# A change to a kernel

A Trainium2 kernel in raw Bass. Each change is traced through the code before it is run; then its result is given, and at the end why.

## The inputs

From the reference program:

~~~python
kernel_name = 'mk_perceiver_d1_seqx_r2_65d08a'
~~~

The reference program's inputs, by name, type and shape:

~~~text
x: float32 [16, 64, 512]
ctx_1024: float32 [16, 1601, 512]
L0_xattn_Wq: float32 [512, 512]
L0_xattn_bq: float32 [512]
L0_xattn_Wk: float32 [512, 512]
L0_xattn_bk: float32 [512]
L0_xattn_Wv: float32 [512, 512]
L0_xattn_bv: float32 [512]
L0_attn_Wq: float32 [64, 512]
L0_attn_Wk: float32 [64, 512]
L0_attn_Wphi: float32 [64]
L0_attn_Wy_w: float32 [512, 512]
L0_attn_Wy_b: float32 [512]
L0_attn_We_w: float32 [512, 64]
L0_attn_We_b: float32 [512]
L0_ffn_gate_weight: float32 [8, 512]
L0_ffn_e_score_correction_bias: float32 [8]
L0_ffn_gate_proj: float32 [8, 256, 512]
L0_ffn_up_proj: float32 [8, 256, 512]
L0_ffn_down_proj: float32 [8, 512, 256]
~~~

## The kernel

This version passes the check below. Parts that the changes do not touch are left out, as marked.

~~~python
from contextlib import ExitStack
import concourse.bass as bass
from concourse import mybir
F32 = mybir.dt.float32
F32R = mybir.dt.float32r
I32 = mybir.dt.int32
ALU = mybir.AluOpType
ACT = mybir.ActivationFunctionType
AX = mybir.AxisListType
ds = bass.ds
LN_EPS = 1e-5
EPS_RHO = 1e-8
# ... lines 13 to 15 left out
P = 128
def perceiver_kernel(nc, x, ctx, ctx_t, wq, bq, wk, bk, wv_t, bv, wqk_t, wphi, wy_t, wy_b, we_t, we_b,
# ... lines 18 to 21 left out
    E, _, I2 = gu_t.shape
    I = I2 // 2
    KD = D // P
    NP = B * SQ // P
# ... lines 26 to 29 left out
    TAIL = SK - (NT - 1) * P
    GROUPS = [(0, 4), (4, 7), (7, 10), (10, 13)]
    RING = 10
# ... lines 33 to 39 stand in the diff
    STRIP = P // 4
    STAGE = ((0, 8), (8, 20))
    WHOLE = (5, 8)
# ... lines 43 to 50 left out
    FIRST_B = LOADS.index(STAGE[1][0])
    NGU, NDN = 8, 7
# ... lines 53 to 63 left out
    with ExitStack() as stack:
        base = (nc.sbuf_base + 63) // 64 * 64
        cursor = [base]
        def place(name, shape, dt=F32, at=None):
            n = 4
            for s in shape[1:]:
                n *= s
            where = cursor[0] if at is None else at
            if at is None:
                cursor[0] += (n + 31) // 32 * 32
            return nc.alloc_sbuf_tensor_at(name, shape, dt, offset=where)
# ... lines 75 to 131 left out
        gu_hi = [place(f"gu_hi{j}", [P, KD, I2], F32R, at=at_plane + 8192 * j) for j in range(2)]
        gu_lo = [place(f"gu_lo{j}", [P, KD, I2], F32R, at=at) for j, at in enumerate(
                 [at_keys, at_keys + 8192, at_vals, at_vals + 8192, at_vals + 16384] + [at_proj + 8192 * j for j in (1, 2, 3)])]
        xt_hi = [place("xt_hi0", [P, KD, P], F32R, at=at_vals + 32768), place("xt_hi1", [P, KD, P], F32R, at=at_proj)]
# ... lines 136 to 147 left out
        h_sb = place("h_sb", [P, I], at=at_probs + 1024)
        ht = [place(f"ht{j}", [P, I // P, P], at=at_probs + 2048 + 1024 * j) for j in range(2)]
        beat = place("beat", [P, 4, E, E], at=at_probs + 4096)
# ... lines 151 to 157 stand in the diff
        x3t_probs = place("x3t3", [P, KD, P], at=at_probs_t)
        o_sb = [place(f"o_sb{j}", [P, D], at=at_probs_t + 2048 * j) for j in range(2)]
        at_x_in = cursor[0]
# ... lines 161 to 166 left out
        xt_lo = [nt_lo, nt_hi]
# ... lines 168 to 173 left out
        mask = place("mask", [P, 2, NP, E])
        small = {"score": place("score", [P, NP * E])}
# ... lines 176 to 207 left out
        small["masked0"] = place("masked0", [P, 4 * E])
        for name, n in (("ones", 2), ("bq_c", KD), ("bk_c", KD), ("kbias", KD), ("cq", NP), ("c0", 1), ("phi_c", 1),
                        ("low_rows", 16), ("minus_low", 1), ("eps_ln", 1), ("eps_rho", 1), ("mx", NCH), ("mx1", 1), ("smax", 1), ("ebias", 1),
                        ("sums", NCH), ("ssum", 1), ("rinv", 1), ("st3", 6 * NP), ("mv3", 2 * NP), ("sd3", NP), ("rs3", NP), ("st1", 6 * NP), ("mv1", 2 * NP), ("sd1", NP),
                        ("rs1", NP), ("st2", 6), ("mv2", 2), ("sd2", 1), ("rs2", 1), ("mx16", 8), ("den", 1),
                        ("den1", 1), ("rden", 1)):
# ... lines 214 to 220 stand in the diff
        gate_sb = place("gate_sb", [P, KD, E])
        row_i = place("row_i", [P, NTILE], I32)
        token_i = place("token_i", [P, NTILE], I32)
        expert_i = place("expert_i", [P, len(LOADS)], I32)
        w12 = place("w12", [P, 2 * NP])
        last_grid = place("last_grid", [P, 2 * NP, 4], at=at_probs + 4096)
# ... lines 227 to 233 stand in the diff
        assert at_late[0] <= late_end, at_late[0] - late_end
        assert cursor[0] <= nc.sbuf_usable_end, cursor[0]
        ps = stack.enter_context(nc.psum_tensor("ps", [P, 8, 512], F32))
        TRA, TRB, OUT, ACC = 4, 5, 6, 7
        def sem(name):
            return stack.enter_context(nc.semaphore(name))
# ... lines 240 to 246 left out
        gu_in = [sem(f"gu_in{j}") for j in range(NGU)]
# ... lines 248 to 256 left out
        pool_const, bk_rep_ok, phi_ok, bwe_ok, vec_const = (sem("pool_const"), sem("bk_rep_ok"), sem("phi_ok"),
# ... lines 258 to 278 left out
            sem("z_ok"), sem("relu_ok"), sem("root_ok"), sem("s16_mm"), sem("s16_max"),
            sem("s16_sub"), sem("s16_exp"), sem("ex_hi_ok"), sem("ex_parts_ok"))
# ... lines 281 to 287 stand in the diff
            sem("logit_mm"), sem("score_ok"), sem("gate_step"), sem("picked_ok"), sem("count_mm"),
            sem("counts_ok"), sem("expert_ok"), sem("w12_ok"), sem("restored"))
        xt_tr, gu_mm, silu_ok, h_ok, h_tr, ht_ok, down_mm, o_ok, y_ok = (
            sem("xt_tr"), sem("gu_mm"), sem("silu_ok"), sem("h_ok"), sem("h_tr"),
# ... lines 292 to 294 left out
        GU, XT, HT, O = 0, 1, 2, 3
        COUNT_BANK = (XT, ACC)
        LOGIT_BANK = (OUT, GU, TRB)
        IDS_BANK = (GU, OUT)
        SPREAD = [ACC, 1, 2, 3]
        SIXTH_SPREAD = [0, 1, 2, 3]
        X3_BANK = [ACC, TRB, ACC, TRA, GU, XT, ACC, TRA]
# ... lines 302 to 339 left out
        def _(sp):
# ... lines 341 to 407 left out
            def load_gu(n, e):
                if n >= NGU:
                    sp.wait_ge(gu_mm, LOADS[n - NGU] + 1)
# ... lines 411 to 416 left out
                sp.dma_start(gu_raw[n % NGU][:], gu_t[ds(e, 1)].rearrange("e (p k) n -> p (e k) n", p=P)
                             ).then_inc(gu_in[n % NGU], 16)
# ... lines 419 to 433 left out
            def store_rows(t):
                sp.wait_ge(y_ok, SUM_ORDER.index(t) + 1)
# ... lines 436 to 477 left out
        def _(pool):
            pool.memset(ident[:], 0.0).then_inc(pool_const, 1)
            pool.memset(sel_f[:], 0.0).then_inc(pool_const, 1)
            pool.memset(ex_t[:], 0.0).then_inc(pool_const, 1)
            pool.memset(ew_t[:], 0.0).then_inc(pool_const, 1)
            pool.memset(phi_sel[:], 0.0).then_inc(pool_const, 1)
            pool.memset(small["before"][:], 1.0).then_inc(pool_const, 1)
            pool.memset(small["low_rows"][:], 0.0).then_inc(pool_const, 1)
            pool.wait_ge(pool_const, 7)
            pool.affine_select(out=ident[:], in_=ident[:], compare_op=ALU.not_equal, fill=1.0, base=0,
                               pattern=[[-1, P]], channel_multiplier=1).then_inc(pool_const, 1)
            bf = small["before"][:, :].rearrange("p (e f) -> p e f", e=E)
            pool.affine_select(out=bf, in_=bf, compare_op=ALU.is_gt, fill=0.0, base=0,
                               pattern=[[1, E], [-1, E]], channel_multiplier=0).then_inc(pool_const, 1)
            for low in range(2):
                if low:
                    pool.wait_ge(pool_const, 11)
                for b in range(BP):
                    v = sel_f[:, :, b * A:(b + 1) * A].rearrange("p (g j) a -> p g j a", j=4)
                    pool.affine_select(out=v, in_=v, compare_op=ALU.not_equal, fill=1.0, base=-b - LOW * low,
                                       pattern=[[-2, 2], [-32, 4], [0, A]], channel_multiplier=1
                                       ).then_inc(pool_const, 1)
            v = small["low_rows"][:, :].rearrange("p (j r) -> p j r", j=4)
            pool.affine_select(out=v, in_=v, compare_op=ALU.not_equal, fill=-1.0, base=-LOW,
                               pattern=[[-32, 4], [-1, 4]], channel_multiplier=1).then_inc(pool_const, 1)
# ... lines 503 to 511 stand in the diff
                if not (isinstance(p, int) and p == 0):
                    wait_apart(pool, scored, p * NCH)
# ... lines 514 to 524 left out
            pool.iota(small["iota_p"][:], [[1, HALF]], base=0, channel_multiplier=0,
                      allow_small_or_imprecise_dtypes=True).then_inc(plan_const, 1)
            pool.iota(small["half_at"][:], [[HALF, 24]], base=0, channel_multiplier=0,
                      allow_small_or_imprecise_dtypes=True).then_inc(plan_const, 1)
            pool.iota(small["chunk_at"][:], [[P, E + 1]], base=0, channel_multiplier=0,
                      allow_small_or_imprecise_dtypes=True).then_inc(plan_const, 1)
            pool.iota(small["dump_at"][:], [[HALF, 2 * NTILE]], base=DUMP, channel_multiplier=1,
                      allow_small_or_imprecise_dtypes=True).then_inc(plan_const, 1)
            for g in range(2):
                pool.iota(small[f"token_id{g}"][:], [[NP * P, 2], [P, NP]], base=-DUMP - P * STAGE[g][0], channel_multiplier=1,
                          allow_small_or_imprecise_dtypes=True).then_inc(plan_const, 1)
            wanted = small["wanted"][:, :].rearrange("p (n s) -> p n s", s=2)
            for g in range(2):
                first, tiles, whole = (0, FIRST_B)[g], STAGE[g][1] - STAGE[g][0], WHOLE[g]
                pool.iota(wanted[:, first:first + whole, 0], [[1, whole]], base=0, channel_multiplier=0,
                          allow_small_or_imprecise_dtypes=True).then_inc(plan_const, 1)
                pool.iota(wanted[:, first:first + whole, 1], [[-2, whole]], base=2 * tiles - 1, channel_multiplier=0,
                          allow_small_or_imprecise_dtypes=True).then_inc(plan_const, 1)
                split = 2 * (tiles - whole)
                pool.iota(wanted[:, first + whole:first + whole + split, 0].rearrange("p (n s) -> p n s", s=2),
                          [[1, tiles - whole], [0, 2]], base=whole, channel_multiplier=0,
                          allow_small_or_imprecise_dtypes=True).then_inc(plan_const, 1)
                pool.iota(wanted[:, first + whole:first + whole + split, 1], [[-1, split]], base=split - 1, channel_multiplier=0,
                          allow_small_or_imprecise_dtypes=True).then_inc(plan_const, 1)
# ... lines 549 to 569 left out
            pool.iota(token_no[:], [[1, NP * P]], base=0, channel_multiplier=0,
                      allow_small_or_imprecise_dtypes=True).then_inc(plan_const, 1)
# ... lines 572 to 595 left out
        def _(act):
            for k in range(KD):
                act.dma_start(wk_sb[:, k, :], wk[k * P:(k + 1) * P, :]).then_inc(wqk_in[k], 16)
                if k == 0:
                    act.dma_start(small["bq_c"][:], bq).then_inc(bias_in, 16)
                    act.dma_start(small["bk_c"][:], bk).then_inc(bias_in, 16)
# ... lines 602 to 604 left out
            act.dma_start(small["gbias"][:], gate_bias.partition_broadcast(P)).then_inc(small_in, 16)
# ... lines 606 to 611 left out
            def root_of_var(out_ap, var_ap, done):
                act.activation(out_ap, var_ap, ACT.Sqrt, bias=small["eps_ln"][:, 0:1]).then_inc(done, 1)
# ... lines 614 to 637 left out
            act.wait_ge(pool_const, POOL_CONSTS)
# ... lines 639 to 666 left out
            def root_half(p, h):
# ... lines 668 to 672 left out
                act.activation(v, v, ACT.Sqrt, bias=small["eps_rho"][:, 0:1]).then_inc(root_ok, 1)
# ... lines 674 to 680 left out
            def exp_pairwise(p):
                act.wait_ge(s16_sub, p + 1)
                act.activation(ex[:], ex[:], ACT.Exp).then_inc(s16_exp, 1)
                act.wait_ge(s16_exp, p + 1)
                act.copy(ex_hi[:], ex[:]).then_inc(ex_hi_ok, 1)
# ... lines 686 to 704 left out
            def copy_x(i):
                act.wait_ge(xt_tr, i + 1)
                if i == 0:
                    act.wait_ge(pv_done, NP * 4)
                if i == 1:
                    act.wait_ge(vproj, NP)
                if i >= 2:
                    act.wait_ge(gu_mm, i - 1)
                into = xt_hi if i in PARTED else xt_f
                act.copy(into[i % 2][:], ps[:, XT, :].rearrange("p (k n) -> p k n", k=KD)).then_inc(xt_f_ok, 1)
            def high_gu(i):
                n = loads_of(i)[0]
                act.wait_ge(gu_in[n % NGU], 16 * (n // NGU + 1))
                act.wait_ge(gu_mm, i - 1)
                for h in range(2):
                    k = slice(2 * h, 2 * h + 2)
                    act.copy(gu_hi[i % 2][:, k, :], gu_raw[n % NGU][:, k, :]).then_inc(wsplit_hi, 1)
            def silu(i):
                act.wait_ge(gu_mm, i + 1)
                if i:
                    act.wait_ge(h_ok, i)
                act.activation(silu_sb[:], ps[:, GU, 0:I], ACT.Silu).then_inc(silu_ok, 1)
            def copy_ht(i):
                act.wait_ge(h_tr, i + 1)
                if i >= 2:
                    act.wait_ge(down_mm, i - 1)
                act.copy(ht[i % 2][:], ps[:, HT, 0:I].rearrange("p (n q) -> p n q", q=P)).then_inc(ht_ok, 1)
            def evict_o(i):
                act.wait_ge(down_mm, i + 1)
                if i >= 2:
                    act.wait_ge(o_out[i % 2], 16 * (i // 2))
                act.copy(o_sb[i % 2][:], ps[:, O, :]).then_inc(o_ok, 1)
# ... lines 737 to 777 left out
            exp_pairwise(6)
            copy_o_t(7)
            root2(7)
            copy_norm_t(7)
            copy_vy(7)
# ... lines 783 to 815 stand in the diff
            silu(6)
# ... lines 817 to 824 stand in the diff
            evict_o(7)
            high_gu(9)
            for i in range(8, NTILE):
                silu(i)
                if i + 1 < NTILE:
                    copy_x(i + 1)
                if 8 < i < NTILE - 1:
                    evict_o(i - 1)
                copy_ht(i)
# ... lines 834 to 842 left out
        def _(dve):
# ... lines 844 to 862 left out
            def apply1(h):
# ... lines 864 to 867 left out
                for t in range(4 * h, 4 * h + 4):
                    dve.tensor_scalar(rows3[:, t, :], rows3[:, t, :], sm["mv1"][:, 2 * t:2 * t + 1],
                                      sm["rs1"][:, t:t + 1], ALU.subtract, ALU.mult).then_inc(ln1_ok, 1)
# ... lines 871 to 874 left out
            def low_x1(t):
# ... lines 876 to 878 left out
                dve.tensor_tensor(lo[:, :, at], ps[:, OUT + t % 2, :].rearrange("p (k n) -> p k n", k=KD),
                                  hi[:, :, at].bitcast(F32), ALU.subtract).then_inc(turned_lo, 1)
# ... lines 881 to 914 left out
            dve.tensor_tensor(wv_lo[:], wv_raw[:], wv_hi[:].bitcast(F32), ALU.subtract).then_inc(wsplit_lo, 1)
            dve.wait_ge(wsplit_hi, 2)
            dve.tensor_tensor(wy_lo[:], wy_raw[:], wy_hi[:].bitcast(F32), ALU.subtract).then_inc(wsplit_lo, 1)
            dve.wait_ge(small_in, 16 * 10)
            dve.wait_ge(pool_const, POOL_CONSTS)
            dve.reduce_sum(sm["minus_low"][:], sm["low_rows"][:], AX.X).then_inc(vec_const, 1)
# ... lines 921 to 928 left out
            def chunk_max(p, c):
                dve.wait_ge(scored, p * NCH + c + 1)
                dve.reduce_max(sm["mx"][:, c:c + 1], ps[:, c, 0:width(c)], AX.X).then_inc(max_step, 1)
            def row_max(p):
                dve.wait_ge(max_step, p * 6 + 4)
                dve.reduce_max(sm["mx1"][:], sm["mx"][:], AX.X).then_inc(max_step, 1)
# ... lines 935 to 948 left out
            def finish_pair(p):
# ... lines 950 to 958 left out
                dve.bn_stats(sm["st3"][:, ds(p * 6, 6)], row(p)).then_inc(st3_ok, 1)
            def low_norm_t(p):
                dve.wait_ge(n_hi, p + 1)
                dve.tensor_tensor(nt_lo[:], ps[:, TRA, :].rearrange("p (k n) -> p k n", k=KD),
                                  nt_hi[:].bitcast(F32), ALU.subtract).then_inc(n_lo, 1)
# ... lines 964 to 990 left out
            def copy_probs_t(p, groups):
                for g in groups:
                    lo, hi = GROUPS[g]
# ... lines 994 to 1004 stand in the diff
            def low_o_t(p):
                dve.wait_ge(o_hi, p + 1)
                dve.tensor_tensor(nt_lo[:], ps[:, TRA, :].rearrange("p (k n) -> p k n", k=KD),
                                  nt_hi[:].bitcast(F32), ALU.subtract).then_inc(o_lo, 1)
            def pairwise_softmax(p):
                dve.wait_ge(s16_mm, p + 1)
                v = ps[:, TRB, :].rearrange("p (i j) -> p i j", j=SQ)
                dve.reduce_max(sm["mx16"][:], v, AX.X).then_inc(s16_max, 1)
                dve.wait_ge(s16_max, p + 1)
                dve.tensor_tensor(ex[:, :].rearrange("p (i j) -> p i j", j=SQ), v,
                                  sm["mx16"][:, :].unsqueeze(2).to_broadcast([P, 8, SQ]), ALU.subtract
# ... lines 1016 to 1046 left out
            def products(p, lo, hi):
                for c in range(lo, hi):
                    dve.wait_ge(spread, p * NC8 + c + 1)
                    v = plane[:, c * 512:(c + 1) * 512]
                    dve.scalar_tensor_tensor(out=v, in0=v, scalar=-ROOT_EPS_RHO, in1=ps[:, spread_bank(p, c), :],
                                             op0=ALU.add, op1=ALU.mult).then_inc(prod, 1)
            def sum_products(p, half):
                dve.wait_ge(prod, p * NC8 + (half + 1) * NC8 // 2)
                h = SQ // 2
                dve.reduce_sum(ew[:, half * h:(half + 1) * h],
                               plane[:, half * h * SQ:(half + 1) * h * SQ].rearrange("p (i j) -> p i j", j=SQ),
                               AX.X).then_inc(ew_red, 1)
# ... lines 1059 to 1063 left out
            def stats3(lo, hi):
                dve.wait_ge(st3_ok, hi)
# ... lines 1066 to 1071 left out
            def apply3(t):
                dve.wait_ge(x2_ok, t + 1)
                dve.tensor_scalar(rows3[:, t, :], rows3[:, t, :], sm["mv3"][:, 2 * t:2 * t + 1],
                                  sm["rs3"][:, t:t + 1], ALU.subtract, ALU.mult).then_inc(ln3_ok, 1)
# ... lines 1076 to 1082 left out
            def link(ins):
                ins.then_inc(gate_step, 1)
                steps[0] += 1
                dve.wait_ge(gate_step, steps[0])
# ... lines 1087 to 1100 left out
            def pick_groups(g):
# ... lines 1102 to 1110 left out
                dve.wait_ge(pool_const, GATE_CONSTS)
                link(dve.tensor_tensor(sm[f"choice{s}"][:, 0:n].rearrange("p (t e) -> p t e", e=E), score,
                                       sm["gbias"][:, :].unsqueeze(1).to_broadcast([P, T, E]), ALU.add))
# ... lines 1114 to 1117 left out
                link(dve.tensor_tensor(masked[:, 0:n].rearrange("p (t e) -> p t e", e=2), pairs_of,
                                       sm[f"gmask{s}"][:, 0:T * G].unsqueeze(2).to_broadcast([P, T * G, 2]), ALU.mult))
            def pick_experts(g):
                lo, hi = SETS[g]
                n = (hi - lo) * E
                s = min(g, 1)
                picked = sm["picked"][:, lo * E:hi * E]
                if g == 0:
# ... lines 1126 to 1146 stand in the diff
                sums = sm["base_m"][:, :].rearrange("p (s e f) -> p s e f", s=2, e=E)
                parts = sm["parts"][:, :].rearrange("p (s e) -> p s e", s=2)
                link(dve.tensor_tensor(sums, parts.unsqueeze(2).to_broadcast([P, 2, E, E]),
                                       sm["before"][:, :].rearrange("p (e f) -> p e f", e=E).unsqueeze(1).to_broadcast([P, 2, E, E]),
                                       ALU.mult))
                link(dve.reduce_sum(sm["base"][:, :].rearrange("p (s e) -> p s e", s=2), sums, AX.X))
            def start_slots(g, T):
# ... lines 1154 to 1157 left out
                dve.tensor_tensor(sm["after"][:], sm["base"][:, 0:E], sm["parts"][:, 0:E], ALU.add)
                dve.tensor_scalar(sm["top"][:], sm["base"][:, E:2 * E], -float(HALF), float(HALF * (n - 1)), ALU.mult, ALU.add)
                dve.scalar_tensor_tensor(out=single, in0=sm["parts"][:, 0:E].unsqueeze(1).to_broadcast([P, T, E]),
                                         scalar=float(P), in1=pos, op0=ALU.mult, op1=ALU.is_le)
                link(dve.scalar_tensor_tensor(out=slot_e, in0=sm["base"][:, 0:E].unsqueeze(1).to_broadcast([P, T, E]),
                                              scalar=float(P), in1=pos, op0=ALU.mult, op1=ALU.add))
# ... lines 1164 to 1169 left out
            def experts(g):
                lo, hi = ((0, FIRST_B), (FIRST_B, len(LOADS)))[g]
                m = hi - lo
                started = sm["started"][:, 0:m * 2 * E].rearrange("p (n s e) -> p n s e", s=2, e=E)
                if g == 0:
                    link(dve.tensor_scalar(sm["base"][:, E:2 * E], sm["base"][:, E:2 * E], sm["room"][:, 0:1], None, ALU.min))
                base = sm["base"][:, :].rearrange("p (s e) -> p s e", s=2)
                wanted = sm["wanted"][:, :].rearrange("p (n s) -> p n s", s=2)[:, lo:hi, :]
                link(dve.tensor_tensor(started, base.unsqueeze(1).to_broadcast([P, m, 2, E]),
                                       wanted.unsqueeze(3).to_broadcast([P, m, 2, E]), ALU.is_le))
                link(dve.reduce_sum(sm["expert_f"][:, 0:m], sm["started"][:, 0:m * 2 * E].rearrange("p (n s) -> p n s", s=2 * E),
                                    AX.X))
                link(dve.tensor_scalar(sm["expert_n"][:, 0:m], sm["expert_f"][:, 0:m], -1.0, None, ALU.add))
                dve.tensor_scalar(expert_i[:, lo:hi], sm["expert_n"][:, 0:m], E - 1, None, ALU.bitwise_and).then_inc(expert_ok, 1)
            def by_token(g, name):
                return sm[name][:, :].rearrange("p (w t) -> p w t", w=2)[:, :, 0:(NA, NP)[g]]
# ... lines 1186 to 1191 stand in the diff
                dve.tensor_tensor(by_token(g, "value"), by_token(g, f"token_id{g}"), by_token(g, "slot"), ALU.subtract)
                link(dve.tensor_copy(by_token(g, "slot_i"), by_token(g, "slot")))
                link(dve.tensor_scalar(by_token(g, "within"), by_token(g, "slot_i"), HALF - 1, None, ALU.bitwise_and))
                for t in range(0, T, 2) if g == 0 else (NA,):
                    ins = dve.tensor_tensor(one_hot[:, :, t:t + 2, :],
                                            sm["iota_p"][:, :].unsqueeze(1).unsqueeze(1).to_broadcast([P, 2, 2, HALF]),
                                            by_token(g, "within")[:, :, t:t + 2].unsqueeze(3).to_broadcast([P, 2, 2, HALF]), ALU.is_equal)
                ins.then_inc(one_hot_ok, 1)
            def mark_grid(g):
                T = (NA, NP)[g]
                n = 2 * (STAGE[g][1] - STAGE[g][0])
                link(dve.tensor_tensor(by_token(g, "start_of"), by_token(g, "slot"), by_token(g, "within"), ALU.subtract))
                grid = sm["grid"][:, 0:2 * T * n].rearrange("p (w t i) -> p w t i", w=2, i=n)
                spot = sm["spot"][:, 0:2 * T * n].rearrange("p (w t i) -> p w t i", w=2, i=n)
                for w in range(2):
                    ins = dve.tensor_tensor(spot[:, w], sm["half_at"][:, 0:n].unsqueeze(1).to_broadcast([P, T, n]),
                                            by_token(g, "start_of")[:, w].unsqueeze(2).to_broadcast([P, T, n]), ALU.is_equal)
# ... lines 1209 to 1259 left out
            def plan_rest():
# ... lines 1261 to 1263 left out
                dve.tensor_tensor(sm["pos"][:, NA * E:(NP + 1) * E].rearrange("p (t e) -> p t e", e=E),
                                  ps[:, COUNT_BANK[1], 0:3 * E].rearrange("p (t e) -> p t e", e=E),
                                  sm["shift"][:, :].unsqueeze(1).to_broadcast([P, 3, E]), ALU.add).then_inc(counts_ok, 1)
# ... lines 1267 to 1277 left out
            def take_ids(g):
                lo, hi = STAGE[g]
                dump = sm["dump_at"][:, :].rearrange("p (i h) -> p i h", h=2)
                dve.wait_ge(ids_mm, g + 1)
                for h in range(2):
                    ins = dve.tensor_tensor(row_i[h * HALF:(h + 1) * HALF, lo:hi],
                                            ps[0:HALF, IDS_BANK[g], 0:2 * (hi - lo)].rearrange("p (i h) -> p i h", h=2)[:, :, h],
                                            dump[0:HALF, lo:hi, h], ALU.add)
                link(ins)
                dve.tensor_scalar(token_i[:, lo:hi], row_i[:, lo:hi], NP * P - 1, None, ALU.bitwise_and).then_inc(ids_ok, 1)
            def weigh():
# ... lines 1289 to 1293 left out
                link(dve.scalar_tensor_tensor(out=sm["wsum"][:], in0=sm["s12"][:, 0:NP], scalar=EPS_TOPK,
                                              in1=sm["s12"][:, NP:2 * NP], op0=ALU.add, op1=ALU.add))
                link(dve.reciprocal(sm["winv"][:], sm["wsum"][:]))
                dve.tensor_tensor(w12[:, :].rearrange("p (w t) -> p w t", w=2),
                                  sm["s12"][:, :].rearrange("p (w t) -> p w t", w=2),
                                  sm["winv"][:, :].unsqueeze(1).to_broadcast([P, 2, NP]), ALU.mult).then_inc(w12_ok, 1)
            def gated(i):
                dve.wait_ge(silu_ok, i + 1)
                if i:
                    dve.wait_ge(h_tr, i)
                dve.tensor_tensor(h_sb[:], silu_sb[:], ps[:, GU, I:2 * I], ALU.mult).then_inc(h_ok, 1)
            def low_gu(i):
                n = loads_of(i)[0]
                for h in range(2):
                    k = slice(2 * h, 2 * h + 2)
                    dve.wait_ge(wsplit_hi, 2 + parted_done(i - 1, 2) + h + 1)
                    dve.tensor_tensor(gu_lo[n % NGU][:, k, :], gu_raw[n % NGU][:, k, :], gu_hi[i % 2][:, k, :].bitcast(F32),
                                      ALU.subtract).then_inc(wsplit_lo, 1)
            def low_x(i):
                dve.wait_ge(xt_f_ok, i + 1)
                dve.wait_ge(gu_mm, i - 1)
                dve.tensor_tensor(xt_lo[i % 2][:], ps[:, XT, :].rearrange("p (k n) -> p k n", k=KD),
                                  xt_hi[i % 2][:].bitcast(F32), ALU.subtract).then_inc(turned_lo, 1)
            def prepare_last():
# ... lines 1318 to 1329 left out
                for j in range(2):
                    dve.tensor_scalar(hits[j][:], token_no[:], last_token[:, j:j + 1], None, ALU.is_equal).then_inc(last_ok, 1)
# ... lines 1332 to 1338 left out
            def weigh_late(j):
# ... lines 1340 to 1343 left out
                dve.scalar_tensor_tensor(out=late_lo[j][:], in0=ps[:, O, :], scalar=row_w[:, j:j + 1],
                                         in1=late_hi[j][:].bitcast(F32), op0=ALU.mult, op1=ALU.subtract).then_inc(o_ok, 1)
# ... lines 1346 to 1354 left out
            def add_sums(t):
                dve.wait_ge(down_mm, NTILE + SUM_ORDER.index(t) + 1)
                if t in DVE_PICKS:
                    dve.wait_ge(restored, NP + 2 * DVE_PICKS.index(t) + 2)
                if t in POOL_PICKS:
                    dve.wait_ge(x_added, NP + 2 * POOL_PICKS.index(t) + 2)
                r = rows3[:, t, :]
                dve.tensor_tensor(r, ps[:, SUM_BANK[t], :], r, ALU.add).then_inc(y_ok, 1)
            def both(t, pairwise, ending):
# ... lines 1364 to 1401 left out
                    parts_of_ex(t - 1)
                if pairwise:
# ... lines 1404 to 1409 stand in the diff
                    products(t - 1, 4, 6)
                low_o_t(t)
                if pairwise:
                    products(t - 1, 6, NC8)
# ... lines 1414 to 1443 left out
            relu_half(6, 1)
            pick_experts(0)
# ... lines 1446 to 1514 stand in the diff
                gated(i)
                if i + 1 in PARTED:
# ... lines 1517 to 1538 left out
        def _(pe):
# ... lines 1540 to 1576 left out
            pe.wait_ge(pool_const, POOL_CONSTS)
# ... lines 1578 to 1603 left out
            def scores(p, chunks):
                if 0 in chunks:
                    pe.wait_ge(q_ready, p + 1)
                for c in chunks:
# ... lines 1608 to 1614 left out
                    else:
                        pe.wait_ge(prod, p * NC8 - 2 * NC8 + c + 5)
# ... lines 1617 to 1622 left out
            def first_part(p):
                pe.wait_ge(ex_t_ok, p + 1)
                if last_pair(p):
                    pe.wait_ge(prod, NP * NC8)
                pe.matmul(ps[:, TRB, 0:2], ex_t[:], small["ones"][:], start=True, stop=True).then_inc(den_mm, 1)
                if not (isinstance(p, int) and p == NP - 1):
                    pe.wait_ge(attended_ok, p + 2)
                pe.wait_ge(vy_ok, p + 1)
                pe.matmul(ps[:, OUT, :], ex_t[:], vy[:], start=True, stop=False)
# ... lines 1632 to 1652 left out
            def values_y(p, lo, hi):
                if lo == 0:
                    pe.wait_ge(n_lo, p + 1)
                    pe.wait_ge(x1_ok, p + 1)
                    if isinstance(p, int) and p == NP - 3:
                        pe.wait_ge(x3_f, 3)
                    if isinstance(p, int) and p == 0:
                        pe.wait_ge(wsplit_lo, 2)
                for k in range(lo, hi):
                    ins = split3(pe, ps[:, ACC, :], nt_hi[:, k, :], nt_lo[:, k, :], wy_hi[:, k, :], wy_lo[:, k, :],
                                 k == 0, k == KD - 1)
                if hi == KD:
                    ins.then_inc(vy_mm, 1)
# ... lines 1666 to 1711 left out
            def pairwise_scores(p):
                if isinstance(p, int) and p == 0:
                    pe.wait_ge(phi_ok, 8)
                if not (isinstance(p, int) and p == NP - 1):
                    pe.wait_ge(pt_act, p * 2 + 4)
                for c in range(NC8):
                    if c % 4 == 0:
                        pe.wait_ge(root_ok, p * 2 + c // 4 + 1)
                    j = c % 4
                    ins = pe.matmul(ps[32 * j:32 * j + 32, TRB, :], phi_sel[:, c // 4, :],
                                    plane[:, c * 512:(c + 1) * 512], start=(c < 4), stop=(c >= 4))
                ins.then_inc(s16_mm, 1)
            def project(p):
# ... lines 1725 to 1727 left out
                else:
                    pe.wait_ge(vy_ok, p)
                    if not last_pair(p):
                        pe.wait_ge(prod, p * NC8 - NC8 + 5)
# ... lines 1732 to 1738 left out
            def turn_ex(p):
                pe.wait_ge(s16_exp, p + 1)
                for m in range(4):
                    ins = pe.transpose(ps[:, TRB, m * P:(m + 1) * P], ex[:, m * P:(m + 1) * P], ident[:])
                ins.then_inc(ex_tr, 1)
            def spread_ex(p, lo, hi):
                if lo == 0:
                    pe.wait_ge(ex_parts_ok, p + 1)
                    if last_pair(p):
                        pe.wait_ge(vy_ok, NP)
                        pe.wait_ge(x2_ok, NP - 1)
                        pe.wait_ge(ex_t_ok, NP)
                    else:
                        pe.wait_ge(vy_ok, p + 1)
                        pe.wait_ge(exp_done, p * NCH + 2 * NCH)
                if isinstance(p, int) and p == 0:
                    pe.wait_ge(sel_ok, 1)
                if isinstance(p, int) and p == NP - 2:
                    pe.wait_ge(counts_ok, 1)
                    if lo >= 4:
                        pe.wait_ge(ids_ok, 1)
                for c in range(lo, hi):
                    if c >= 4:
                        pe.wait_ge(prod, p * NC8 + c - 4 + 1)
                    strip = slice(c % 4 * STRIP, (c % 4 + 1) * STRIP)
                    pe.matmul(ps[:, spread_bank(p, c), :], sel[strip, c, :], ex_parts[strip, :], start=True, stop=True
                              ).then_inc(spread, 1)
            def turn_x3(t):
                pe.wait_ge(ln3_ok, t + 1)
                free, count = {0: (x1_ok, NP - 2), 1: (den_ok, 2 * NP - 6), 2: (x3_f, 1), 3: (n_lo, NP - 2),
                               4: (exp_done, NP * NCH), 5: (exp_done, NP * NCH), 6: (prod, NP * NC8), 7: (prod, NP * NC8)}[t]
                pe.wait_ge(free, count)
# ... lines 1771 to 1786 left out
            def count(g):
                lo, hi = ((0, NA), (NA, NP))[g]
                T = hi - lo
                picked = small["picked"][:, lo * E:(hi + 1) * E]
                pe.wait_ge(picked_ok, g + 2)
                pe.wait_ge(x3_f, (NA, NP - 1)[g])
                pe.matmul(ps[:, COUNT_BANK[g], 0:(T + 1) * E], lower[:], picked, start=True, stop=False)
                for t in range(T):
                    ins = pe.matmul(ps[:, COUNT_BANK[g], (t + 1) * E:(T + 1) * E].rearrange(
                                        "p (u e) -> p u e", e=E), ones_sq[:],
                                    picked[:, t * E:(t + 1) * E].unsqueeze(1).to_broadcast([P, T - t, E]),
                                    start=False, stop=(t == T - 1))
                ins.then_inc(count_mm, 1)
            def ids(g):
                T = (NA, NP)[g]
                n = 2 * (STAGE[g][1] - STAGE[g][0])
                pe.wait_ge(one_hot_ok, g + 1)
                pe.wait_ge(grid_ok, g + 1)
                if g == 0:
                    pe.wait_ge(score_ok, 2)
                    pe.wait_ge(prod, (NP - 2) * NC8 + 1)
                else:
                    pe.wait_ge(tmp_ok, NP)
                grid = small["grid"][:, 0:2 * T * n].rearrange("p (n i) -> p n i", i=n)
                for t in range(T):
                    for w in range(2):
                        ins = pe.matmul(ps[0:HALF, IDS_BANK[g], 0:n], one_hot[:, w, t, :], grid[:, w * T + t, :],
                                        start=(t == 0 and w == 0), stop=(t == T - 1 and w == 1))
                ins.then_inc(ids_mm, 1)
            def turn_x(i):
                pe.wait_ge(xg_in[i % 4], 16 * (i // 4 + 1))
                if i == 0:
                    pe.wait_ge(prod, (NP - 2) * NC8 + 6)
                else:
                    pe.wait_ge(xt_f_ok, i)
                if i - 1 in PARTED:
                    pe.wait_ge(turned_lo, NP + parted_done(i - 1))
                for k in range(KD):
# ... lines 1825 to 1831 stand in the diff
                    pe.wait_ge(gu_in[n % NGU], 16 * (n // NGU + 1))
                if i:
                    pe.wait_ge(h_ok, i)
# ... lines 1835 to 1859 stand in the diff
                    pe.wait_ge(ht_ok, i)
                else:
                    pe.wait_ge(prod, NP * NC8 - NC8)
                for n in range(2):
                    ins = pe.transpose(ps[:, HT, n * P:(n + 1) * P],
                                       h_sb[:, :].rearrange("p (q n) -> p n q", n=2)[:, n, :], ident[:])
                ins.then_inc(h_tr, 1)
            def down(i):
                pe.wait_ge(ht_ok, i + 1)
                loads = loads_of(i)
                for n in loads:
                    pe.wait_ge(dn_in[n % NDN], 16 * (n // NDN + 1))
                if i:
                    pe.wait_ge(o_ok, i)
                rows_each = P // len(loads)
                for k in range(I // P):
                    for j, n in enumerate(loads):
                        at = slice(j * rows_each, (j + 1) * rows_each)
                        ins = pe.matmul(ps[at, O, :], ht[i % 2][:, k, at], dn_raw[n % NDN][:, k, :], start=(k == 0),
                                        stop=(k == I // P - 1))
                ins.then_inc(down_mm, 1)
# ... lines 1881 to 1937 left out
            values_y(6, 0, KD)
# ... lines 1939 to 1946 left out
            pairwise_scores(6)
            attend(7, 2)
            turn_ex(6)
            attend(7, 3, (GROUPS[3][0], GROUPS[3][0] + 1))
            count(0)
            spread_ex(6, 0, 4)
            attend(7, 3, (GROUPS[3][0] + 1, NT))
# ... lines 1954 to 1964 stand in the diff
            turn_h(0)
            gate_up(1)
# ... lines 1967 to 2006 stand in the diff
            down(7)
            def weights_of_rows():
# ... lines 2009 to 2090 left out
~~~

## The check

Each version is built for the chip and then run in the instruction-level simulator with its race detector on. The run must end, and the outputs must be finite and agree with the reference within bounds. A version can fail by a data race, a semaphore race, a deadlock, NaN or inf, wrong values, a read of memory that it has not written, or a refusal by the build. The simulator fills memory that was never written with NaN and refuses most reads of bytes that still belong to an earlier tile. The race detector takes semaphore waits and drains, with what follows from them, as order. Queue order serves between TensorE's matmuls and transposes, except in the row-tile case below; on another engine it does not order a compute instruction's write after an earlier compute instruction's read, whatever the distance. It also counts as data races, when nothing orders them, two engines on one PSUM bank and 32-partition quadrant, reads included; two matmuls from different row tiles of one tiling mode into one bank and quadrant; and two Pool instructions in which different Q7 cores both read or both write the same 16 partitions, the cores being counted from each operand's start partition. A wait on an engine's compute instruction covers its earlier compute instructions. Most reads of SBUF or PSUM bytes last written under another tensor's name are refused, padding included.

## Change 1, to the kernel above

~~~diff
--- before.py
+++ after.py
@@ -33,7 +33,7 @@
     NC8 = SQ * SQ // 512
     LOW = 8
     POOL_CONSTS = 14
-    GATE_CONSTS = POOL_CONSTS + 5
+    GATE_CONSTS = POOL_CONSTS + 4
     SETS = ((0, 4), (4, 6), (6, 8))
     NA = 6
     HALF = P // 2
@@ -151,7 +151,7 @@
         tie = place("tie", [P, 4, E, E], at=at_probs + 5120)
         early = {}
         for j, (name, n) in enumerate((("choice0", 4 * E), ("kept0", 4 * E), ("rank0", 4 * E), ("grp0", 4 * E // 2),
-                                       ("grank0", 4 * E // 2), ("gmask0", 4 * E // 2), ("index0", 4 * E), ("higher0", 4))):
+                                       ("grank0", 4 * E // 2), ("gmask0", 4 * E // 2))):
             early[name] = place(name, [P, n], at=at_probs + 128 * j)
         at_probs_t = cursor[0]
         probs_t = place("probs_t", [P, NT, P])
@@ -214,7 +214,6 @@
             small[name] = place(name, [P, n])
         small["gbias"] = place("gbias", [P, E])
         small["before"] = place("before", [P, E * E])
-        small["expert_no"] = place("expert_no", [P, E])
         small["picked"] = place("picked", [P, (NP + 1) * E])
         lower = place("lower", [P, P])
         ones_sq = place("ones_sq", [P, P])
@@ -227,7 +226,7 @@
         row_w = place("row_w", [P, 2], at=at_probs + 4096 + 256)
         last_token = place("last_token", [P, 2], at=at_probs + 4096 + 288)
         for name, n in (("choice1", 2 * E), ("grp1", E), ("grank1", E), ("gmask1", E), ("kept1", 2 * E), ("rank1", 2 * E),
-                        ("index1", 2 * E), ("higher1", 2), ("s12", 2 * NP), ("wsum", NP), ("winv", NP),
+                        ("s12", 2 * NP), ("wsum", NP), ("winv", NP),
                         ("score_m", 2 * NP * E)):
             small[name] = place(name, [P, n], at=at_late[0])
             at_late[0] += (n * 4 + 31) // 32 * 32
@@ -281,7 +280,7 @@
         ex_tr, ex_t_ok, spread, prod, ew_red, ew_ok, den_mm, den_ok, rden_ok, part_mm, tmp_ok, x2_ok = (
             sem("ex_tr"), sem("ex_t_ok"), sem("spread"), sem("prod"), sem("ew_red"), sem("ew_ok"), sem("den_mm"),
             sem("den_ok"), sem("rden_ok"), sem("part_mm"), sem("tmp_ok"), sem("x2_ok"))
-        st3_ok = sem("st3_ok")
+        st3_ok, mask_ok = sem("st3_ok"), sem("mask_ok")
         ln3_stat, ln3_sd, ln3_rs, ln3_ok, x3_tr, x3_f = (sem("ln3_stat"), sem("ln3_sd"), sem("ln3_rs"), sem("ln3_ok"),
                                                          sem("x3_tr"), sem("x3_f"))
         logit_mm, score_ok, gate_step, picked_ok, count_mm, counts_ok, expert_ok, w12_ok, restored = (
@@ -503,9 +502,7 @@
             pool.memset(lower[:], 1.0).then_inc(pool_const, 1)
             pool.memset(ones_sq[:], 1.0).then_inc(pool_const, 1)
             pool.memset(small["picked"][:], 0.0).then_inc(pool_const, 1)
-            pool.iota(small["expert_no"][:], [[1, E]], base=0, channel_multiplier=0,
-                      allow_small_or_imprecise_dtypes=True).then_inc(pool_const, 1)
-            pool.wait_ge(pool_const, POOL_CONSTS + 4)
+            pool.wait_ge(pool_const, POOL_CONSTS + 3)
             pool.affine_select(out=lower[:], in_=lower[:], compare_op=ALU.is_gt, fill=0.0, base=0,
                                pattern=[[1, P]], channel_multiplier=-1).then_inc(pool_const, 1)
             def pair_inputs(p):
@@ -783,33 +780,33 @@
             copy_x(0)
             silu(0)
             copy_x(1)
+            copy_ht(0)
             relu_first(7)
+            silu(1)
+            copy_x(2)
             root_half(7, 0)
-            copy_ht(0)
             root_half(7, 1)
             root3(6, 7)
-            copy_x(2)
-            silu(1)
-            exp_pairwise(7)
+            copy_ht(1)
             evict_o(0)
-            copy_ht(1)
             silu(2)
             copy_x(3)
+            exp_pairwise(7)
             evict_o(1)
             copy_ht(2)
+            silu(3)
             copy_x(4)
-            silu(3)
             evict_o(2)
+            copy_ht(3)
+            silu(4)
+            copy_x(5)
+            evict_o(3)
             copy_x3(6)
-            copy_ht(3)
+            copy_ht(4)
             root3(7, 8)
-            silu(4)
+            silu(5)
             copy_x3(7)
             gate_score(2)
-            copy_x(5)
-            evict_o(3)
-            copy_ht(4)
-            silu(5)
             copy_x(6)
             evict_o(4)
             copy_ht(5)
@@ -817,8 +814,8 @@
             copy_x(7)
             evict_o(5)
             copy_ht(6)
+            silu(7)
             high_gu(8)
-            silu(7)
             evict_o(6)
             copy_ht(7)
             copy_x(8)
@@ -994,11 +991,12 @@
                     dve.wait_ge(probs_tr, p * 4 + g + 1)
                     dve.tensor_copy(probs_t[:, lo:hi, :],
                                     ps[:, TRA, 0:(hi - lo) * P].rearrange("p (k n) -> p k n", n=P)).then_inc(pt_dve, 1)
-            def normalise(p):
+            def inverse_sum(p):
                 dve.wait_ge(exp_done, p * NCH + NCH)
                 dve.reduce_sum(sm["ssum"][:], sm["sums"][:], AX.X).then_inc(rinv_step, 1)
                 dve.wait_ge(rinv_step, p * 2 + 1)
                 dve.reciprocal(sm["rinv"][:], sm["ssum"][:]).then_inc(rinv_step, 1)
+            def normalise(p):
                 dve.wait_ge(rinv_step, p * 2 + 2)
                 dve.wait_ge(pv_done, p * 4 + 4)
                 dve.tensor_scalar(norm[:], ps[:, OUT, :], sm["rinv"][:, 0:1], None, ALU.mult).then_inc(attended_ok, 1)
@@ -1126,21 +1124,9 @@
                     dve.wait_ge(probs_tr, NP * 4)
                 beaten(g, f"rank{s}", ("masked0", "kept1")[s], E)
                 dve.tensor_scalar(picked, sm[f"rank{s}"][:, 0:n], 2.0, None, ALU.is_lt).then_inc(picked_ok, 1)
-            def mark_higher(g):
-                lo, hi = SETS[g]
-                T = hi - lo
-                n = T * E
-                s = min(g, 1)
-                picked = sm["picked"][:, lo * E:hi * E]
-                dve.wait_ge(picked_ok, g + 1)
-                index = sm[f"index{s}"][:, 0:n].rearrange("p (t e) -> p t e", e=E)
-                link(dve.tensor_tensor(index, picked.rearrange("p (t e) -> p t e", e=E),
-                                       sm["expert_no"][:, :].unsqueeze(1).to_broadcast([P, T, E]), ALU.mult))
-                link(dve.reduce_max(sm[f"higher{s}"][:, 0:T], index, AX.X))
-                link(dve.tensor_tensor(mask[:, 1, lo:hi, :], index,
-                                       sm[f"higher{s}"][:, 0:T].unsqueeze(2).to_broadcast([P, T, E]), ALU.is_equal))
-                link(dve.tensor_tensor(mask[:, 0, lo:hi, :], picked.rearrange("p (t e) -> p t e", e=E), mask[:, 1, lo:hi, :],
-                                       ALU.subtract))
+                for w in range(2):
+                    dve.tensor_scalar(mask[:, w, lo:hi, :].rearrange("p t e -> p (t e)"), sm[f"rank{s}"][:, 0:n], float(w), None,
+                                      ALU.is_equal).then_inc(mask_ok, 1)
             def by_expert(v, n):
                 return v.rearrange("p (t e) -> p t e", e=E)[:, 0:n, :]
             def bases():
@@ -1186,6 +1172,7 @@
             def mark_rows(g):
                 T = (NA, NP)[g]
                 slot_m = sm["slot_m"][:, 0:2 * T * E].rearrange("p (w t e) -> p w t e", w=2, e=E)
+                dve.wait_ge(mask_ok, (4, 6)[g])
                 link(dve.tensor_tensor(slot_m, by_expert(sm["slot_e"][:, :], T).unsqueeze(1).to_broadcast([P, 2, T, E]),
                                        mask[:, :, 0:T, :], ALU.mult))
                 link(dve.reduce_sum(by_token(g, "slot"), slot_m, AX.X))
@@ -1404,6 +1391,7 @@
                     gather_ex_t(t - 1)
                 if pairwise:
                     products(t - 1, 0, 4)
+                inverse_sum(t)
                 normalise(t)
                 if pairwise:
                     sum_products(t - 1, 0)
@@ -1446,69 +1434,65 @@
             pick_groups(1)
             pairwise_softmax(6)
             pick_experts(1)
+            inverse_sum(7)
             parts_of_ex(6)
             measure_full()
             fill_full()
-            mark_higher(0)
-            mark_higher(1)
+            normalise(7)
             mark_rows(0)
-            normalise(7)
+            products(6, 0, 1)
+            low_o_t(7)
             mark_grid(0)
-            products(6, 0, 2)
-            low_o_t(7)
             gather_ex_t(6)
-            experts(0)
             add_x(7)
             stats2(7)
+            take_ids(0)
             norm2(7)
-            take_ids(0)
-            products(6, 2, 4)
             denominators(6)
+            experts(0)
             low_norm_t(7)
             copy_qk(7)
-            products(6, 4, 6)
+            products(6, 1, NC8)
             sum_products(6, 0)
             sum_half(7, 0)
-            products(6, 6, NC8)
             gated(0)
             sum_products(6, 1)
             place_sums(6)
+            gated(1)
             sum_half(7, 1)
             relu_half(7, 1)
             finish_pair(6)
             stats3(6, 7)
-            gated(1)
             inverse3(6, 7, 3)
             apply3(6)
             keep_left()
+            gated(2)
             pairwise_softmax(7)
             parts_of_ex(7)
             gather_ex_t(7)
-            products(7, 0, 4)
-            gated(2)
-            products(7, 4, NC8)
+            products(7, 0, 6)
+            gated(3)
+            products(7, 6, NC8)
             sum_products(7, 0)
             sum_products(7, 1)
             place_sums(7)
             denominators(7)
-            gated(3)
+            gated(4)
             finish_pair(7)
             stats3(7, 8)
             inverse3(7, 8, 4)
             apply3(7)
-            gated(4)
+            gated(5)
             pick_groups(2)
             pick_experts(2)
-            mark_higher(2)
-            gated(5)
+            gated(6)
             plan_rest()
             mark_rows(1)
             mark_grid(1)
             experts(1)
-            gated(6)
             take_ids(1)
+            gated(7)
             low_gu(8)
-            gated(7)
             low_x(8)
             low_gu(9)
             for i in range(8, NTILE):
@@ -1825,7 +1809,7 @@
                     ins = pe.transpose(ps[:, XT, k * P:(k + 1) * P],
                                        xg[i % 4][:, :].rearrange("p (q k) -> p k q", k=KD)[:, k, :], ident[:])
                 ins.then_inc(xt_tr, 1)
-            def gate_up(i):
+            def gate_up(i, lo=0, hi=KD):
                 pe.wait_ge(xt_f_ok, i + 1)
                 loads = loads_of(i)
                 for n in loads:
@@ -1835,25 +1819,26 @@
                 else:
                     pe.wait_ge(ids_ok, 1)
                 if i in PARTED:
-                    hi, lo, w_hi, w_lo = xt_hi[i % 2], xt_lo[i % 2], gu_hi[i % 2], gu_lo[loads[0] % NGU]
+                    x_hi, x_lo, w_hi, w_lo = xt_hi[i % 2], xt_lo[i % 2], gu_hi[i % 2], gu_lo[loads[0] % NGU]
                     pe.wait_ge(wsplit_hi, 2 + parted_done(i, 2))
                     for k in range(KD):
-                        pe.matmul(ps[:, GU, :], hi[:, k, :], w_hi[:, k, :], start=(k == 0), stop=False)
+                        pe.matmul(ps[:, GU, :], x_hi[:, k, :], w_hi[:, k, :], start=(k == 0), stop=False)
                     pe.wait_ge(turned_lo, NP + parted_done(i))
                     for k in range(KD):
-                        pe.matmul(ps[:, GU, :], lo[:, k, :], w_hi[:, k, :], start=False, stop=False)
+                        pe.matmul(ps[:, GU, :], x_lo[:, k, :], w_hi[:, k, :], start=False, stop=False)
                     pe.wait_ge(wsplit_lo, 2 + parted_done(i, 2))
                     for k in range(KD):
-                        ins = pe.matmul(ps[:, GU, :], hi[:, k, :], w_lo[:, k, :], start=False, stop=(k == KD - 1))
+                        ins = pe.matmul(ps[:, GU, :], x_hi[:, k, :], w_lo[:, k, :], start=False, stop=(k == KD - 1))
                     ins.then_inc(gu_mm, 1)
                     return
                 rows_each = P // len(loads)
-                for k in range(KD):
+                for k in range(lo, hi):
                     for j, n in enumerate(loads):
                         at = slice(j * rows_each, (j + 1) * rows_each)
                         ins = pe.matmul(ps[at, GU, :], xt_f[i % 2][:, k, at], gu_raw[n % NGU][:, k, :], start=(k == 0),
                                         stop=(k == KD - 1))
-                ins.then_inc(gu_mm, 1)
+                if hi == KD:
+                    ins.then_inc(gu_mm, 1)
             def turn_h(i):
                 pe.wait_ge(h_ok, i + 1)
                 if i:
@@ -1954,11 +1939,11 @@
             turn_attended(7)
             project(7)
             ids(0)
+            first_part(6)
             norm_t(7)
-            first_part(6)
             pairwise_qk(7)
+            values_y(7, 0, KD)
             spread_ex(6, 4, NC8)
-            values_y(7, 0, KD)
             turn_x(0)
             gate_up(0)
             turn_x(1)
@@ -1967,40 +1952,41 @@
             second_part(6)
             turn_x(2)
             down(0)
-            pairwise_scores(7)
             turn_h(1)
             gate_up(2)
-            turn_ex(7)
-            spread_ex(7, 0, 4)
+            pairwise_scores(7)
             turn_x(3)
             down(1)
+            turn_h(2)
+            turn_ex(7)
+            gate_up(3, 0, 2)
+            spread_ex(7, 0, 4)
+            gate_up(3, 2, KD)
+            turn_x(4)
             spread_ex(7, 4, NC8)
-            turn_h(2)
-            gate_up(3)
-            turn_x(4)
             down(2)
+            turn_h(3)
+            gate_up(4)
             first_part(7)
             turn_x3(6)
+            turn_x(5)
+            down(3)
             second_part(7)
-            turn_h(3)
-            gate_up(4)
+            turn_h(4)
+            gate_up(5)
             turn_x3(7)
             logits(6)
             logits(7)
-            turn_x(5)
-            down(3)
-            turn_h(4)
-            gate_up(5)
-            count(1)
             turn_x(6)
             down(4)
             turn_h(5)
             gate_up(6)
-            ids(1)
+            count(1)
             turn_x(7)
             down(5)
             turn_h(6)
             gate_up(7)
+            ids(1)
             down(6)
             turn_h(7)
             turn_x(8)
~~~

### Trace

1. The diff, hunk by hunk.
 - `GATE_CONSTS` goes from 19 to 18. The names `index0`, `higher0`, `expert_no`, `index1`, `higher1` go. The late area after `rank1` moves down 96 bytes with E=8.
 - `mask_ok` is added. Pool loses the iota of `expert_no` and waits for 17.
 - ACT: expert work `silu`, `copy_x`, `copy_ht`, `evict_o` is re-interleaved with pair 7.
 - DVE: `normalise` splits into `inverse_sum` and `normalise`. `mark_higher` is replaced by two `is_equal` writes into `mask` inside `pick_experts`. `mark_rows` waits on `mask_ok`. The tail is reordered.
 - PE: `gate_up(i, lo, hi)` can run in two halves, and the tail is reordered. Banks touched are GU 0, XT 1, HT 2, O 3, TRA, TRB, OUT and ACC.

2. Pool count. There are 7 memsets, 2 selects, 4 selector writes and 1 for `low_rows`, making 14. Three memsets follow: 17, which is the new wait. The select on `lower` gives 18 = `GATE_CONSTS`, so the counts agree.

3. Meaning of `mask`. Before, w=1 was the higher expert index and w=0 the other. Now w=0 is rank 0 and w=1 is rank 1. `picked` is rank < 2, so exactly two picks with distinct ranks give the same union. Does anything need index order? `by_token`, `token_id` and `w12` all carry w consistently, and `wsum` adds both parts. A tie is the only danger. `beaten` has a `tie` buffer, its lines are left out, and the older code also needed exactly two picked. Swapping w only permutes a token's two rows.

4. Operands: `mask[:, w, lo:hi, :]` flattened is contiguous, (hi-lo)*8 elements, and `rank` has the same n. Both lie in SBUF. Legal.

5. `mask_ok`: sets 0, 1 and 2 give 2, 4 and 6. `mark_rows(0)` waits 4 and reads tiles 0 to 5; `mark_rows(1)` waits 6 and reads 0 to 7. `rank1` is rewritten in `pick_experts(2)`; the reads of set 1 are covered by the wait for 4. `rank0` is not reused for sets 1 and 2.

6. Waits lost with `mark_higher`: its `picked_ok` wait, covered by `mask_ok`, and its links. Did those links cover a late write of `fill_full` to `slot_e`, read at once by `mark_rows(0)`? Now only `normalise(7)` lies between. `start_slots` ends its printed part in a link, but the body of `fill_full` is left out. `plan_rest` already stood directly before `mark_rows(1)`. Its printed write of `pos` is followed by hidden lines. No printed line shows a race.

7. `inverse_sum(7)` waits for the exponentials of pair 7. `pick_experts(0)` already waited `probs_tr` 32, so they are done. `rinv` was read by `normalise(6)`; `pick_groups` links after it, whose waits cover that read. `normalise(7)` waits `rinv_step` 16. Ordered.

8. The head of the tail. DVE runs `normalise(7)`, `mark_rows(0)`, `products(6,0,1)`, `low_o_t(7)`, `mark_grid(0)`. PE `ids(0)` waits for `prod` 49, exactly product 48+1, which freed bank 0. PE `turn_attended(7)` needs only `normalise(7)`, so `low_o_t(7)` is met. `take_ids(0)` gives `ids_ok`, which `spread_ex(6,4,8)` waits for before reusing bank 0.

9. `first_part(6)` now comes before `norm_t(7)`. It writes OUT after `attended_ok` 8 and TRB after `ex_t_ok` 7. Could project(7) still be unread in OUT? `project` waits for `vy_ok` and, for other pairs, the product of c=4, which is bank ACC, so it uses ACC. `values_y(7)` writes ACC after `x1_ok` 8, after `add_x(7)`. It needs `low_norm_t(7)`, placed before `products(6,1,NC8)`. No cycle appears. The waits of `pairwise_qk` are left out; DVE now reaches `copy_qk(7)` with `prod` at 49 where it was 52.

10. First expert tiles. `turn_x(0)` waits `prod` 54, `turn_h(0)` 56. ACT: `copy_x(0)`, `silu(0)`, `copy_x(1)`, `copy_ht(0)`. DVE `sum_half(7,0)` precedes `gated(0)`, so `relu_first(7)` is fed. `gated(1)` needs `silu_ok` 2 and `h_tr` 1; ACT has `silu(1)` before the root work. `place_sums(6)` precedes `gated(1)`, so `second_part(6)` and `turn_x(2)` follow, then `copy_x(2)` and both root halves. `gate_up(2)` has `xt_f_ok` 3 and `pairwise_scores(7)` has `root_ok` 16.

11. Middle trip. `down(1)` needs `ht_ok` 2; ACT `copy_ht(1)` follows `root3(6,7)`, fed by `stats3(6,7)` before `gated(2)`. `silu(2)` precedes `exp_pairwise(7)`, and DVE `gated(2)` precedes `pairwise_softmax(7)`. `turn_h(2)`, `turn_ex(7)` follow.

12. Split `gate_up(3)`: both calls wait `xt_f_ok` 4 and `h_ok` 3. k=0 starts, k=3 stops, and `gu_mm` rises once, at `hi == KD`. Can `spread_ex(7,0,4)` disturb the open group in bank 0? The Trainium skill's PSUM page says that a first matmul clears flags over its own bank and quadrants only. The last pair's waits (`vy_ok`, `x2_ok`, `ex_t_ok`) point to ACC, OUT and TRB; `spread_bank` itself is left out. Bank 1 or 3 would already have met the expert tiles, so GU is the one new question; `SPREAD` has no 0.

13. `spread_ex(7,4,8)` waits `prod` 57 to 60, while `products(7,0,6)` supplies up to 62 before `gated(3)`. `first_part(7)` needs 64, after `gated(3)`, whose `silu(3)` has `gu_mm` 4.

14. `down(3)` has `ht_ok` 4 and `o_ok` 3. `turn_x3(7)` needs `apply3(7)`, which needs `root3(7,8)`; ACT reaches it after `copy_ht(4)`, and `turn_h(4)` precedes `turn_x3(7)`. `silu(5)` has `gu_mm` 6. `logits(7)` needs `copy_x3(7)`, which comes next. Each is met.

15. Last trips. `gated(6)` needs `gate_up(6)`, before `count(1)`. `plan_rest` then has its counts. `gate_up(7)` needs `h_ok` 7 and `xt_f_ok` 8, nothing from `take_ids(1)`. `ids(1)` follows both marks. `take_ids(1)`, then `gated(7)`, with `silu(7)` now before `high_gu(8)`. `low_gu(8)` follows. No cycle.

16. Renamed parts of `gate_up` (`x_hi`, `x_lo`) avoid clashing with `hi` and `lo`, and the PARTED branch returns early with full k. `s12` and later names only shift down within the same late area.

17. Weighing: the riskiest new access is the read of `mask` in `mark_rows`, closed by `dve.wait_ge(mask_ok, (4, 6)[g])`. Residual doubt lies in the hidden ends of `fill_full`, the waits of `pairwise_qk` and `spread_bank`. The printed lines show no fault, so the forecast is a pass.

Verdict before the run: it passes the check (chance of passing: 77 in 100).

### Result

The version passed the check. It also gave the right result on a Trainium2 chip.

## Why change 1 passed

A near version deadlocked:

~~~text
DeadlockException: Deadlock detected!
simulate(): machine quiescent with 55 timeline(s) still parked — deadlock:
  core 0 I-1167: parked on SemWait { wait: SyncWait { sync_type: semaphore, id: 146, ant_name: Some("ids_ok"), wait_mode: sem_ge_imm, wait_value: Some(1), wait_reg: None }, receive_overhead_ns: 8 }
  core 0 I-1569: parked on SemWait { wait: SyncWait { sync_type: semaphore, id: 199, ant_name: Some("n_tr"), wait_mode: sem_ge_imm, wait_value: Some(8), wait_reg: None }, receive_overhead_ns: 8 }
[cut]
~~~

From that version to this one:

~~~diff
--- before.py
+++ after.py
@@ -1441,4 +1441,5 @@
             normalise(7)
             mark_rows(0)
+            products(6, 0, 1)
             low_o_t(7)
             mark_grid(0)
@@ -1452,5 +1453,5 @@
             low_norm_t(7)
             copy_qk(7)
-            products(6, 0, NC8)
+            products(6, 1, NC8)
             sum_products(6, 0)
             sum_half(7, 0)
~~~

The tightest spot is the Vector tail around `take_ids(0)`. That call waits for `ids_mm` 1, which comes from `ids(0)` on TensorE. Before its matmuls `ids(0)` runs `pe.wait_ge(prod, (NP - 2) * NC8 + 1)`. With `NP` and `NC8` both 8 this is `prod` 49, the first product of pair 6. In this version `products(6, 0, 1)` stands before `low_o_t(7)`, so 49 is reached before Vector blocks.

The near version had only `products(6, 0, NC8)` after `take_ids(0)`, which closes a cycle. `take_ids(0)` waits for `ids(0)`, and `ids(0)` waits for a product queued behind `take_ids(0)`. The printed part of the message shows neither of those two waits, only consequences. `ids_ok` 1 is raised by `take_ids(0)`. `n_tr` 8 is likely raised by `norm_t(7)`, queued behind `ids(0)` on TensorE. The engines that own I-1167 and I-1569 are not named. The two runs differ only in where the first product of pair 6 is issued: the added `products(6, 0, 1)`, and the later call that now starts at 1.

The kernel before the change had `products(6, 0, 2)` ahead of `take_ids(0)`, which gave the same protection. The rule comes from the code: an increment that a waited-for instruction needs must not sit behind that wait on the same engine.

The trace in hindsight. The forecast was right. Step 8 decided it: it places `products(6,0,1)` ahead and matches `ids(0)`'s wait to `prod` 49, though it does not spell out the cycle if that line moved. Steps 6, 9 and 12 rested on left-out lines: the end of `fill_full`, the waits of `pairwise_qk`, the bank of `project`, and `spread_bank`; step 8's bank for product 48+1 also rests on `spread_bank`. The pass settles that these bring no fault the check can see. The chip run gave the right result as well.

To carry over. When work is reordered on one engine, compare each wait value on the other engines with the increments issued before the next blocking wait. Here a single product kept ahead of `take_ids(0)` is what satisfies `ids(0)`.
